# A change to a kernel

A Trainium2 kernel in raw Bass. Each change is traced through the code before it is run; then its result is given, and at the end why.

## The inputs

From the reference program:

~~~python
kernel_name = 'mk_gnn_resnorm_d1_gnn_r32_ce6c53'
~~~

The reference program's inputs, by name, type and shape:

~~~text
x: float32 [3125, 128]
src: int32 [53125]
dst: int32 [53125]
edge_attr_64: float32 [53125, 64]
L0_gnn_u: float32 [1, 4]
L0_gnn_W1: float32 [192, 128]
L0_gnn_b1: float32 [128]
L0_gnn_g1: float32 [128]
L0_gnn_be1: float32 [128]
L0_gnn_W2: float32 [256, 256]
L0_gnn_b2: float32 [256]
L0_gnn_g2: float32 [256]
L0_gnn_be2: float32 [256]
L0_gnn_Wl: float32 [256, 128]
L0_gnn_bl: float32 [128]
~~~

## The kernel

This version passes the check below. Parts that the changes do not touch are left out, as marked.

~~~python
from contextlib import ExitStack
import concourse.bass as bass
from concourse import mybir
F32 = mybir.dt.float32
BF16 = mybir.dt.bfloat16
I32 = mybir.dt.int32
ALU = mybir.AluOpType
ACT = mybir.ActivationFunctionType
AX_X = mybir.AxisListType.X
P = 128
EPS = 1e-5
TINY = 1e-20
TILES = 4
GROUP = TILES * P
U = 4
KEEP = 3
WIN = 64
BEYOND = 64
WIDE = 256
def gnn_kernel(nc, x, src, dst, ea, W1, b1, g1, be1, W2, b2, g2, be2, Wl, bl, out):
    N, F = x.shape
    E, FE = ea.shape
    H2 = W2.shape[1] // P
    NT = 25
    PN = N // NT
    NG = (E + GROUP - 1) // GROUP
    NI = NG // U
    assert F == P and FE * 2 == P and NT * PN == N and NG == NI * U and H2 == 2
    LAST = E - (NG - 1) * GROUP
    LP = LAST // TILES
    LR = LAST - LP * TILES
    PAD = N
    YROWS = 25 * P
    NB = (N + WIDE) // WIDE
    NAGG = NB * WIDE
    assert NAGG >= N + WIN and NI % 2 == 0
    CH = 4 * PN
    CHUNKS = [(c, min(CH, N - c)) for c in range(0, N, CH)]
    NC = len(CHUNKS)
    DVE_MEAN = 2
    DVE_RELU = 6
    BATCH = [(t, min(4, NT - t)) for t in range(0, NT, 4)]
    DVE_NORM = [int(3 <= b < len(BATCH) - 1) for b in range(len(BATCH))]
    POOL_Z = list(range(1, len(BATCH) - 1))
    XLOADS = [BATCH[0:1], BATCH[1:2], BATCH[2:4], BATCH[4:]]
    YSAVES = [BATCH[0:2], BATCH[2:4], BATCH[4:6], BATCH[6:]]
    ytab = nc.dram_tensor("ytab", (YROWS, F), F32, kind="Internal").ap()
    h2x_dram = nc.dram_tensor("h2x_dram", (NT, P, H2 * PN), F32, kind="Internal").ap()
    spill = nc.dram_tensor("spill", (NI, P, TILES * F), F32, kind="Internal").ap()
    rc_dram = nc.dram_tensor("rc_dram", (N,), F32, kind="Internal").ap()
    hot_dram = nc.dram_tensor("hot_dram", (NI, P, U * TILES * WIN), BF16, kind="Internal").ap()
    ctx = ExitStack()
    with ctx:
        def sb(name, shape, dt=F32):
            return ctx.enter_context(nc.sbuf_tensor(name, shape, dt))
        def pb(name, shape):
            return ctx.enter_context(nc.psum_tensor(name, shape, F32))
        def sem(name):
            return ctx.enter_context(nc.semaphore(name))
        GF = TILES * F
# ... lines 61 to 74 left out
        srci = sb("srci", [P, TILES, NG], I32)
# ... lines 76 to 88 left out
        RCN = NI // 2 - 5
        RCP = (N - 1) // RCN // 8 * 8
        XTP = NT // RCN
        NODEIN = 16 * ((H2 + 1) * (RCN + 1) + 3 + 3 * H2)
        TAB = 16 * (len(YSAVES) + 1)
        ghot = work2[:, :, :].rearrange("p q w -> p (q w)")
        wsum = srci[:, :, :].rearrange("p j g -> p (j g)").bitcast(F32)[:, 0:U * WIN].rearrange(
            "p (q w) -> p q w", q=U)
        giota = hotb[:, :, :].rearrange("p q w -> p (q w)").bitcast(F32)
        at = NI * KEEP * GF
        def tail(n):
            nonlocal at
            at -= n
            return res[:, at:at + n]
# ... lines 103 to 114 left out
        def head(n):
            nonlocal near
            near += n
            return res[:, near - n:near]
# ... lines 119 to 135 left out
        mv2 = head(2 * H2)
        assert H2 * N + NT * F + (H2 + H2 + 1) * P <= 9 * KEEP * GF and near <= (NI - 3) * KEEP * GF
        w2x = agg[:, 0:H2 * P]
        h2x = agg[:, H2 * P:H2 * P + H2 * PN]
        assert NT == NI - 1 and all((i + 1) * KEEP * GF <= NI * KEEP * GF - N + i * PN for i in range(NT))
        psT = [pb(f"psT{i}", [P, 512]) for i in range(2)]
        psH = [pb(f"psH{i}", [P, GF]) for i in range(2)]
        psC = [pb(f"psC{i}", [P, GF]) for i in range(2)]
        psS = pb("psS", [P, 512])
        psX = pb("psX", [P, 512])
        psA = [psH[0], psH[1], psC[0], psC[1]]
        negu = psX[:, 0:F].unsqueeze(1).broadcast_to([P, TILES, F])
        BANK = [psT[0], psT[1], psS] + psA
        s_x = [sem(f"x_loaded{k}") for k in range(len(XLOADS))]
# ... lines 150 to 157 left out
        s_dv = sem("dve_chain")
        s_rowf = sem("rows_as_float")
        s_rowt = sem("rows_turned")
        s_idx = sem("indices_ready")
        s_xps = sem("x_turned_psum")
        s_xt = sem("xt_ready")
        s_yps = sem("y_psum")
        s_ysb = sem("y_ready")
        s_zr = sem("zeros_ready")
        s_tab = sem("table_written")
        x_ps = sem("w2_x_psum")
        x_out = sem("w2_x_copied")
        x_saved = sem("w2_x_saved")
        ea_loaded = [sem(f"ea_loaded{i}") for i in range(2)]
        ea_turned = sem("ea_turned")
        eat_ready = sem("eat_ready")
        prod_ready = sem("ea_product_ready")
        gathered = [sem(f"gathered{i}") for i in range(U)]
        h_ready = sem("h_ready")
        sq_ready = sem("sq_ready")
        h_summed = sem("h_summed")
        sq_summed = sem("sq_summed")
        s_folded = sem("sums_folded")
        spilled = sem("spilled")
        hotb_ready = sem("hotb_ready")
        cnt_ps = sem("cnt_psum_ready")
        cnt_added = sem("cnt_added")
        s_set = sem("memory_preset")
        s_bn1 = sem("bn1_chain")
        s_sqrt1 = sem("bn1_sqrt")
        s_uin = sem("diag_u_ready")
        s_ups = sem("u_spread")
        reload = sem("group_back")
        slot_passed = sem("slot_passed")
        hot_saved = sem("hot_saved")
        hot_back = [sem(f"hot_back{i}") for i in range(2)]
        sums_over = sem("sums_over")
# ... lines 195 to 227 left out
        s_z = sem("z_ready")
# ... lines 229 to 240 left out
        def c(i, n=1):
            return col[:, i:i + n]
        def resg(i, q):
            return res[:, bass.ds((i * KEEP + q) * GF, GF)]
        def slot(i, q):
            return resg(i, q) if q < KEEP else away
        def sq_fold(k):
            return sq[:, 0, k * F:(k + 1) * F]
        def tiles(g):
            return g.rearrange("p (j f) -> p j f", j=TILES)
        def first(i, q, back_by):
            return isinstance(i, int) and U * i + q < back_by
        def normalise(act, b, zv, zov):
            t0, n = BATCH[b]
            act.wait_ge(s_ln, b + 1)
            for t in range(t0, t0 + n - DVE_NORM[b]):
                act.activation(zov[:, t, :], zv[:, t, :], ACT.Identity, bias=nm3[0:PN, t:t + 1],
                               scale=rs3[0:PN, t:t + 1]).then_inc(s_zo, 1)
        def counts_out(q):
            q.dma_start(cntc[0:PN, :], cnt[0:1, 0:N]).then_inc(s_cc, 16)
        def counts_to_dram(q):
            q.wait_ge(s_rc, 2)
            q.dma_start(rc_dram.rearrange("(p t) -> p t", t=NT), cntc[0:PN, :]).then_inc(s_rcd, 16)
        def counts_back(q, k):
            q.dma_start(cnt[:, bass.ds(k * RCP, RCP)], rc_dram[bass.ds(k * RCP, RCP)].partition_broadcast(P)
                        ).then_inc(s_rcb, 16)
        def last_counts_back(q):
            q.dma_start(cnt[:, RCN * RCP:N], rc_dram[RCN * RCP:N].partition_broadcast(P)).then_inc(s_rcb, 16)
        def invert_counts(dve):
            dve.wait_ge(s_cc, 16)
            dve.tensor_scalar(cntc[0:PN, :], cntc[0:PN, :], 1.0, None, ALU.max).then_inc(s_rc, 1)
            dve.wait_ge(s_rc, 1)
            dve.reciprocal(cntc[0:PN, :], cntc[0:PN, :]).then_inc(s_rc, 1)
        def general(dve, resg):
# ... lines 275 to 283 left out
            dve.tensor_tensor(loc[:, :, :], loc[:, :, :],
                              psT[0][:, 0:NG].unsqueeze(1).broadcast_to([P, TILES, NG]), ALU.add).then_inc(g_iota, 1)
            with dve.Fori(0, NI) as i:
                for q in range(U):
# ... lines 288 to 294 left out
                    with dve.Fori(0, NB) as b:
# ... lines 296 to 300 left out
                        dve.wait_ge(g_hot, NB * g + b + 1)
                        dve.tensor_scalar(now, now, float(WIDE), None, ALU.add).then_inc(g_iota, 1)
                        dve.wait_ge(g_summed, NB * g + b + 1)
                        a = agg[:, bass.ds(b * WIDE, WIDE)]
                        n = cnt[:, bass.ds(b * WIDE, WIDE)]
                        dve.tensor_tensor(a, a, psH[0][:, 0:WIDE], ALU.add)
                        dve.tensor_tensor(n, n, psH[1][:, 0:WIDE], ALU.add).then_inc(g_added, 1)
                        dve.wait_ge(g_added, NB * g + b + 1)
            none = res[:, NI * KEEP * GF - NAGG:NI * KEEP * GF]
# ... lines 310 to 319 left out
        def _(sp):
            def load_lists():
                sp.wait_ge(s_rowset, 1)
                for r, d in ((srow, src), (drow, dst)):
                    sp.dma_start(r[0:NG - 1, :].bitcast(I32),
                                  d[0:(NG - 1) * GROUP].rearrange("(g e) -> g e", e=GROUP)).then_inc(s_rows, 16)
                    sp.dma_start(r[NG - 1:NG, 0:LAST].bitcast(I32),
                                  d[(NG - 1) * GROUP:E].rearrange("(g e) -> g e", g=1)).then_inc(s_rows, 16)
# ... lines 328 to 350 left out
            def load_ea(i, q):
                if not first(i, q, 2):
                    sp.wait_ge(ea_turned, U * i + q - 1)
                s = ea_loaded[q % 2]
                sp.dma_start(ear[:, q % 2, :],
                             ea[bass.ds((i * U + q) * GROUP, GROUP), :].rearrange(
                                 "(p j) f -> p (j f)", j=TILES)).then_inc(s, 16)
# ... lines 358 to 381 left out
            sp.dma_start(ear[LP + 1:P, 1, :],
                         zr[n1:n1 + n2].rearrange("(p f) -> p f", f=TILES * FE)).then_inc(s, 16)
            sp.wait_ge(spilled, 16 * NI)
            sp.wait_ge(hot_saved, 16 * NI)
            sp.wait_ge(s_folded, 3)
            wide = sp.value_load(rowi[0:1, 0:1], min_val=0, max_val=N)
            def load_hot(i, par):
                sp.dma_start((hotb, hotb2)[par][:, :, :].rearrange("p q w -> p (q w)"),
                             hot_dram[bass.ds(i, 1), :, :].rearrange("a p w -> (a p) w")
                             ).then_inc(hot_back[par], 16)
            def load_back(i):
                sp.wait_ge(m_ready, U * i + 1)
                sp.sem_inc(slot_passed, 1)
                sp.wait_ge(reload, 16 * (i + 1))
                sp.sem_inc(slot_passed, 1)
                sp.dma_start(resg(i, 0), spill[bass.ds(i + 1, 1), :, :].rearrange("a p f -> (a p) f")
                             ).then_inc(reload, 16)
            h2v = h2.rearrange("p (h t c) -> p h t c", h=H2, t=NT)
            xnv2 = xn[0:PN, :].rearrange("p (t f) -> p t f", t=NT)
            def load_nodes(k, half):
                for h in range(H2 if half == 0 else 0):
                    sp.dma_start(h2v[:, h, bass.ds(k * XTP, XTP), :],
                                 h2x_dram[bass.ds(k * XTP, XTP), :, h * PN:(h + 1) * PN].rearrange("t p c -> p t c")
                                 ).then_inc(s_nodein, 16)
                if half == 1:
                    sp.dma_start(xnv2[:, bass.ds(k * XTP, XTP), :],
                                 x[bass.ds(k * XTP * PN, XTP * PN), :].rearrange("(t p) f -> p t f", p=PN)
                                 ).then_inc(s_nodein, 16)
                    counts_back(sp, k)
            def load_rest():
                last_counts_back(sp)
                for h in range(H2):
                    sp.dma_start(h2v[:, h, RCN * XTP:NT, :],
                                 h2x_dram[RCN * XTP:NT, :, h * PN:(h + 1) * PN].rearrange("t p c -> p t c")
                                 ).then_inc(s_nodein, 16)
                sp.dma_start(xnv2[:, RCN * XTP:NT, :],
                             x[RCN * XTP * PN:N, :].rearrange("(t p) f -> p t f", p=PN)).then_inc(s_nodein, 16)
            def load_weights():
                sp.dma_start(w2, W2[F:2 * F, :]).then_inc(s_nodein, 16)
                sp.dma_start(wl.rearrange("p (k c) -> p k c", k=H2), Wl.rearrange("(k p) c -> p k c", k=H2)
                             ).then_inc(s_nodein, 16)
                sp.dma_start(blr[0:PN, :], bl.partition_broadcast(PN)).then_inc(s_nodein, 16)
            with sp.If(wide < WIN):
                load_hot(0, 0)
                sp.dma_start(back, spill[0, :, :]).then_inc(reload, 16)
# ... lines 427 to 430 left out
                def load_step(i, par):
                    sp.wait_ge(hotf_ready, U * (i - 1))
                    sp.sem_inc(slot_passed, 1)
                    load_hot(i, par)
                    load_back(i - 1)
# ... lines 436 to 438 left out
                sp.wait_ge(s_rcd, 16)
                with sp.Fori(2, 5) as k:
                    for par in range(2):
                        load_step(2 * k + par, par)
                load_weights()
                with sp.Fori(5, NI // 2) as k:
                    for par in range(2):
                        load_step(2 * k + par, par)
                        load_nodes(k - 5, par)
                load_rest()
            with sp.Else():
                sp.dma_start(back, spill[0, :, :]).then_inc(g_back, 16)
                with sp.Fori(1, NI) as i:
                    sp.wait_ge(g_m, U * i)
                    sp.sem_inc(slot_passed, 1)
                    sp.dma_start(back, spill[bass.ds(i, 1), :, :].rearrange("a p f -> (a p) f")
                                 ).then_inc(g_back, 16)
                sp.wait_ge(g_m, NG)
# ... lines 457 to 459 left out
                sp.wait_ge(s_rcd, 16)
                with sp.Fori(0, RCN) as k:
                    for half in range(2):
                        load_nodes(k, half)
# ... lines 464 to 475 left out
        def _(pool):
            pool.memset(srow.bitcast(I32), PAD)
            pool.memset(drow.bitcast(I32), PAD).then_inc(s_rowset, 1)
            pool.memset(ident[:, :], 0.0).then_inc(s_pool, 1)
            pool.wait_ge(s_pool, 1)
            pool.affine_select(out=ident[:, :], in_=ident[:, :], compare_op=ALU.not_equal, fill=1.0, base=0,
                               pattern=[[-1, P]], channel_multiplier=1).then_inc(s_ident, 1)
            pool.memset(zeros, 0.0).then_inc(s_zr, 1)
            pool.iota(iota[:, :], [[1, WIN]], base=0, channel_multiplier=0,
                      allow_small_or_imprecise_dtypes=True)
            pool.memset(onesb[:, :], 1.0)
            pool.memset(ones[:, :], 1.0)
            pool.memset(epsc[:, :], EPS)
            pool.memset(cnt[:, :], 0.0)
            pool.drain().then_inc(s_set, 1)
            pool.wait_ge(s_tab, TAB)
            pool.wait_ge(s_idx, 1)
            def gather(i, q):
                g = U * i + q
                if g >= U:
                    pool.wait_ge(h_ready, g - U + 1)
                if q == KEEP and i:
                    pool.wait_ge(spilled, 16 * i)
                    pool.wait_ge(sq_ready, g - U + 1)
                    pool.wait_ge(h_summed, g - U + 1)
                if i == NI - 1 and q == 0:
                    pool.wait_ge(x_ps, NT)
                rows = res[:, (i * KEEP + q) * GF:(i * KEEP + q + 1) * GF] if q < KEEP else away
                for j in range(TILES):
                    pool.indirect_dma_start(
                        rows[:, j * F:(j + 1) * F], None, ytab,
                        bass.IndirectOffsetOnAxis(ap=srci[:, j, g:g + 1], axis=0)
                    ).then_inc(gathered[q], 16)
            for i in range(NI):
                for q in range(U):
                    gather(i, q)
            def add_window(i, q):
                g = U * i + q
                base = nc.values_load(basei[0:1, bass.ds(g, 1)], engines=(mybir.EngineType.Pool,), min_val=0,
                                      max_val=N, skip_runtime_bounds_check_because="dst holds node numbers")
                pool.wait_ge(wsum_ready, g + 1)
                if not first(i, q, 1):
                    pool.wait_ge(agg_added, g)
                w = agg[:, bass.ds(base, WIN)]
                pool.tensor_tensor(w, w, wsum[:, q, :], ALU.add).then_inc(agg_added, 1)
            wide = pool.value_load(rowi[0:1, 0:1], min_val=0, max_val=N)
            pool.wait_ge(agg_set, 2)
            pool.tensor_scalar(agg[:, :], agg[:, :], c(C_U), -1.0, ALU.mult, ALU.mult).then_inc(agg_set, 1)
            pool.wait_ge(agg_set, 3)
            with pool.If(wide < WIN):
                for i in range(2):
                    for q in range(U):
                        add_window(i, q)
                with pool.Fori(1, NI // 2) as k:
                    for i in (2 * k, 2 * k + 1):
                        for q in range(U):
# ... lines 532 to 541 left out
            for t in range(NT):
                rows = xn[0:PN, t * F:(t + 1) * F]
                last = pool.tensor_tensor(rows, rows, blr[0:PN, :], ALU.add)
            last.then_inc(s_bl, 1)
            pool.wait_ge(s_bl, 2)
            for b in POOL_Z:
                t0, n = BATCH[b]
                zb = z[0:PN, t0 * F:(t0 + n) * F]
                pool.wait_ge(s_relu, b + 1)
                pool.tensor_tensor(zb, zb, xn[0:PN, t0 * F:(t0 + n) * F], ALU.add).then_inc(s_z, 1)
        @block.tensor
        def _(pe):
            pe.wait_ge(s_ident, 1)
            def turn_lists():
                pe.wait_ge(s_rowf, 2)
                for k, r in enumerate((srowf, drowf)):
                    rv = r[0:NG, :].rearrange("g (p j) -> g j p", j=TILES)
                    for j in range(TILES):
                        last = pe.transpose((psS, psX)[k][:, j * NG:(j + 1) * NG], rv[:, j, :], ident[0:NG, 0:NG])
                    last.then_inc(s_rowt, 1)
                pe.transpose(psT[0][0:1, 0:NG], rowst[0:NG, 0:1], ident[0:NG, 0:NG])
                pe.transpose(psT[1][0:1, 0:NG], rowst[0:NG, 2:3], ident[0:NG, 0:NG]).then_inc(s_rowt, 1)
            xv = xn0[0:PN, :].rearrange("p (t f) -> p t f", t=NT)
            xtv = xt0.rearrange("f (p t) -> f t p", t=NT)
            def turn_x(b):
                t0, n = BATCH[b]
                pe.wait_ge(s_x[next(k for k, part in enumerate(XLOADS) if BATCH[b] in part)], 16)
                if b >= 2:
                    pe.wait_ge(s_xt, b - 1)
                for t in range(n):
                    last = pe.transpose(psC[b % 2][:, t * PN:(t + 1) * PN], xv[:, t0 + t, :], ident[0:PN, 0:PN])
                last.then_inc(s_xps, 1)
            LISTS = len(BATCH) - 1
            turn_x(0)
            for b, (t0, n) in enumerate(BATCH):
                if b + 1 < len(BATCH):
                    turn_x(b + 1)
                pe.wait_ge(s_xt, b + 1)
                if b == 0:
                    pe.wait_ge(s_wsgn, 1)
                if b == LISTS:
                    turn_lists()
                if b >= 2:
                    pe.wait_ge(s_ysb, b - 1)
                for t in range(n):
                    last = pe.matmul(psH[b % 2][0:PN, t * F:(t + 1) * F], xtv[:, t0 + t, :], w1x[:, :],
                                     start=True, stop=True)
                last.then_inc(s_yps, 1)
            pe.wait_ge(s_idx, 1)
            pe.wait_ge(s_set, 1)
            pe.wait_ge(s_wsgn, 2)
            def product(i, q):
                g = U * i + q
                pe.wait_ge(ea_loaded[q % 2], 16 * (2 * i + q // 2 + 1) if not (isinstance(i, int) and g == NG - 1)
                           else 16 * (2 * i + q // 2 + 4))
                if not first(i, q, 2):
                    pe.wait_ge(eat_ready, g - 1)
                for b in range(2):
                    last = pe.transpose(psT[q % 2][:, b * P:(b + 1) * P], ear[:, q % 2, b * P:(b + 1) * P], ident[:, :])
                last.then_inc(ea_turned, 1)
                pe.wait_ge(eat_ready, g + 1)
                if not first(i, q, 2):
                    pe.wait_ge(h_ready, g - 1)
                for b in range(2):
                    last = pe.matmul(psH[q % 2][:, b * 2 * F:(b + 1) * 2 * F], eat[:, q % 2, b * P:(b + 1) * P],
                                     w1e[:, :, :].rearrange("p a f -> p (a f)"), start=True, stop=True)
                last.then_inc(prod_ready, 1)
            def counts(i, q):
                g = U * i + q
                pe.wait_ge(hotb_ready, g + 1)
                if not first(i, q, 2):
                    pe.wait_ge(cnt_added, g - 1)
                for j in range(TILES):
                    last = pe.matmul(psC[q % 2][:, 0:WIN], onesb[:, :], hotb[:, q, j * WIN:(j + 1) * WIN],
                                     start=(j == 0), stop=(j == TILES - 1))
                last.then_inc(cnt_ps, 1)
            def x_product(i):
                pe.wait_ge(cnt_added, U * i + 1)
                for h in range(H2):
                    last = pe.matmul(psC[0][:, h * PN:(h + 1) * PN], w2x[:, h * P:(h + 1) * P],
                                     xt0[:, bass.ds(i * PN, PN)], start=True, stop=True)
                last.then_inc(x_ps, 1)
            def edge_step(i):
                turned_out = not (isinstance(i, int) and i == NI - 1)
                for q in range(U):
                    product(i, q)
                    if q == 2 and turned_out:
                        pe.wait_ge(x_out, i + 1)
                    counts(i, q)
                    if q == 1 and turned_out:
                        x_product(i)
            edge_step(0)
            with pe.Fori(1, NI - 1) as i:
                edge_step(i)
            edge_step(NI - 1)
            for k in range(2):
                pe.wait_ge(s_folded, k + 1)
                last = pe.matmul(psT[0][:, k:k + 1], sq_fold(k), ones[:, :], start=True, stop=True)
            last.then_inc(s_folded, 1)
            pe.wait_ge(s_uin, 1)
            pe.matmul(psX[:, 0:F], work[:, 3, F:2 * F], work[:, 3, 0:F], start=True, stop=True).then_inc(s_ups, 1)
            wide = pe.value_load(rowi[0:1, 0:1], min_val=0, max_val=N)
            def window_sum(i, q):
                g = U * i + q
                pe.wait_ge(m_ready, g + 1)
                pe.wait_ge(hotf_ready, g + 1)
                if not first(i, q, 4):
                    pe.wait_ge(wsum_ready, g - 3)
                for j in range(TILES):
                    n = min(WIN + BEYOND, (TILES - j) * WIN)
                    last = pe.matmul(psA[q][:, 0:n], mx[:, q, j * F:(j + 1) * F], hotf[:, q, j * WIN:j * WIN + n],
                                     start=(j == 0), stop=(j == TILES - 1))
                last.then_inc(summed, 1)
            pe.wait_ge(cnt_added, NG)
            with pe.If(wide < WIN):
                for q in range(U):
                    window_sum(0, q)
                with pe.Fori(1, NI) as i:
                    for q in range(U):
                        window_sum(i, q)
            with pe.Else():
                pe.wait_ge(g_base, 1)
                pe.matmul(psT[0][:, 0:NG], work[0:1, 3, F:2 * F], work[0:1, 2, 0:NG], start=True,
                          stop=True).then_inc(g_base, 1)
                with pe.Fori(0, NG) as g:
                    with pe.Fori(0, NB) as b:
                        pe.wait_ge(g_m, g + 1)
                        pe.wait_ge(g_hot, NB * g + b + 1)
                        for j in range(TILES):
                            pe.matmul(psH[0][:, 0:WIDE], mx[:, 0, j * F:(j + 1) * F], ghot[:, j * WIDE:(j + 1) * WIDE],
                                      start=(j == 0), stop=(j == TILES - 1))
                        for j in range(TILES):
                            last = pe.matmul(psH[1][:, 0:WIDE], work[:, 3, F:2 * F],
                                             ghot[:, j * WIDE:(j + 1) * WIDE], start=(j == 0), stop=(j == TILES - 1))
                        last.then_inc(g_summed, 1)
            pe.wait_ge(s_w2s, 1)
            for h in range(H2):
                last = pe.matmul(psX[:, 2 * F + h:2 * F + h + 1], w2[:, h * P:(h + 1) * P], c(C_U), start=True,
                                 stop=True)
            last.then_inc(s_w2s, 1)
# ... lines 682 to 700 left out
                    for h in range(H2):
                        n0 = h * N + (t0 + t) * PN
                        last = pe.matmul(o, h2r[:, n0:n0 + PN], wl[:, h * F:(h + 1) * F], start=(h == 0),
                                         stop=(h == H2 - 1))
                last.then_inc(s_ops, 1)
        @block.scalar
        def _(act):
            act.dma_start(w1x[:, :], W1[0:F, :]).then_inc(s_w1x, 16)
            act.dma_start(gbc, g1.partition_broadcast(P)).then_inc(s_w1x, 16)
            for b, (t, n) in enumerate(BATCH):
                act.wait_ge(s_yps, b + 1)
                act.activation(ysb[0:PN, t * F:(t + n) * F], psH[b % 2][0:PN, 0:n * F], ACT.Copy).then_inc(s_ysb, 1)
            def turned(i, q):
                g = U * i + q
                act.wait_ge(ea_turned, g + 1)
                if not first(i, q, 2):
                    act.wait_ge(prod_ready, g - 1)
                act.activation(eat[:, q % 2, :], psT[q % 2][:, 0:2 * P], ACT.Copy).then_inc(eat_ready, 1)
            def squares(i, q):
                g = U * i + q
                act.wait_ge(h_ready, g + 1)
                if q == KEEP:
                    act.dma_start(spill[bass.ds(i, 1), :, :].rearrange("a p f -> (a p) f"), away).then_inc(spilled, 16)
                elif q == KEEP - 1:
                    act.wait_ge(hotb_ready, U * i + U)
                    act.dma_start(hot_dram[bass.ds(i, 1), :, :].rearrange("a p w -> (a p) w"),
                                  hotb[:, :, :].rearrange("p q w -> p (q w)")).then_inc(hot_saved, 16)
                if not first(i, q, 2):
                    act.wait_ge(sq_summed, g - 1)
                act.activation(sq[:, q % 2, :], slot(i, q), ACT.Square).then_inc(sq_ready, 1)
            def x_product_out(i):
                act.wait_ge(x_ps, i + 1)
                if not (isinstance(i, int) and i == 0):
                    act.wait_ge(x_saved, 16 * i)
                act.activation(h2x, psC[0][:, 0:H2 * PN], ACT.Copy).then_inc(x_out, 1)
                act.wait_ge(x_out, i + 1)
                act.dma_start(h2x_dram[bass.ds(i, 1), :, :].rearrange("a p c -> (a p) c"), h2x).then_inc(x_saved, 16)
            def edge_step(i):
                for q in range(U):
                    if q < U - 1:
                        turned(i, q + 1)
                    elif not (isinstance(i, int) and i == NI - 1):
                        turned(i + 1, 0)
                    squares(i, q)
                    if q == 1 and not (isinstance(i, int) and i == NI - 1):
                        x_product_out(i)
            act.wait_ge(s_idx, 1)
            turned(0, 0)
            edge_step(0)
            act.wait_ge(s_tab, TAB)
            with act.Fori(1, NI - 1) as i:
                edge_step(i)
            edge_step(NI - 1)
            act.wait_ge(s_bn1, 4)
            act.activation(c(C_SD), c(C_V), ACT.Sqrt).then_inc(s_sqrt1, 1)
            wide = act.value_load(rowi[0:1, 0:1], min_val=0, max_val=N)
            def hot_rows(i, q, par, uses):
                g = U * i + q
                if q == 0:
                    act.wait_ge(hot_back[par], 16 * uses)
                if not first(i, q, 4):
                    act.wait_ge(summed, g - 3)
                act.activation(hotf[:, q, :], (hotb, hotb2)[par][:, q, :], ACT.Copy).then_inc(hotf_ready, 1)
            def window_out(i, q):
                g = U * i + q
                act.wait_ge(summed, g + 1)
                if not first(i, q, 4):
                    act.wait_ge(agg_added, g - 3)
                act.activation(wsum[:, q, :], psA[q][:, 0:WIN], ACT.Copy).then_inc(wsum_ready, 1)
            def spread_step(i, par, uses):
                for q in range(U):
                    hot_rows(i, q, par, uses)
                    if q >= 2:
                        window_out(i, q - 2)
                    elif not (isinstance(i, int) and i == 0):
                        window_out(i - 1, q + 2)
            act.wait_ge(prod_ready, NG)
            with act.If(wide < WIN):
                for par in range(2):
                    spread_step(par, par, 1)
                with act.Fori(1, NI // 2) as k:
                    for par in range(2):
                        spread_step(2 * k + par, par, k + 1)
# ... lines 784 to 800 left out
            def relu(n):
                c0, cw = CHUNKS[n]
                for h in range(H2 if n >= DVE_RELU else 1):
                    act.activation(h2r[:, h * N + c0:h * N + c0 + cw], h2[:, h * N + c0:h * N + c0 + cw], ACT.Relu,
                                   bias=colh[:, 12 + h:13 + h], scale=colh[:, 10 + h:11 + h]).then_inc(s_h2r, 1)
# ... lines 806 to 815 left out
        def _(dve):
            chain = [0]
            def link(ins):
                chain[0] += 1
                ins.then_inc(s_dv, 1)
                dve.wait_ge(s_dv, chain[0])
            dve.memset(w1e[:, :, :], 0.0).then_inc(s_w, 1)
            dve.wait_ge(s_w1x, 32)
            link(dve.tensor_scalar(sgn, gbc, 0.0, 2.0, ALU.is_ge, ALU.mult))
            link(dve.tensor_scalar(sgn, sgn, -1.0, None, ALU.add))
            dve.tensor_tensor(w1x[:, :], w1x[:, :], sgn, ALU.mult).then_inc(s_wsgn, 1)
            xtv = xt0.rearrange("f (p t) -> f t p", t=NT)
            def turned_x(b):
                t0, n = BATCH[b]
                dve.wait_ge(s_xps, b + 1)
                dve.tensor_copy(xtv[:, t0:t0 + n, :], psC[b % 2][:, 0:n * PN].rearrange("f (t p) -> f t p", t=n)
                                ).then_inc(s_xt, 1)
# ... lines 833 to 835 left out
            dve.tensor_copy(srowf[0:NG, :], srow[0:NG, :].bitcast(I32))
            link(dve.tensor_copy(drowf[0:NG, :], drow[0:NG, :].bitcast(I32)))
            turned_x(2)
            dve.tensor_reduce(rowst[0:NG, 0:1], drowf[0:NG, :], AX_X, ALU.min)
            turned_x(3)
            link(dve.tensor_reduce(rowst[0:NG, 1:2], drowf[0:NG, :], AX_X, ALU.max))
            turned_x(4)
            dve.tensor_scalar(drowf[0:NG, :], drowf[0:NG, :], rowst[0:NG, 0:1], None, ALU.subtract).then_inc(s_rowf, 1)
# ... lines 844 to 846 left out
            dve.wait_ge(s_rowt, 3)
            link(dve.tensor_copy(srci[:, :, :].rearrange("p j g -> p (j g)"), psS[:, 0:TILES * NG]))
            dve.wait_ge(s_cols, 16 * 6)
            for a in range(2):
                last = dve.tensor_tensor(w1e[:, a, :], w1e[:, a, :], sgn, ALU.mult)
            last.then_inc(s_wsgn, 1)
            dve.tensor_copy(loc[:, :, :].rearrange("p j g -> p (j g)"), psX[:, 0:TILES * NG])
            link(dve.tensor_reduce(rowc[0:1, 0:1], psT[1][0:1, 0:NG], AX_X, ALU.max))
            dve.tensor_copy(rowi[0:1, 0:1], rowc[0:1, 0:1])
            link(dve.tensor_copy(basei[0:1, :], psT[0][0:1, 0:NG]))
            dve.memset(col[:, C_M:C_M + 1], 0.0).then_inc(s_idx, 1)
            def onehot_b(i, q):
                g = U * i + q
                if not first(i, q, 4):
                    dve.wait_ge(cnt_ps, g - 3)
                    dve.wait_ge(hot_saved, 16 * i)
                dve.tensor_tensor(hotb[:, q, :].rearrange("p (j w) -> p j w", j=TILES),
                                  iota[:, :].unsqueeze(1).broadcast_to([P, TILES, WIN]),
                                  loc[:, :, bass.ds(g, 1)].broadcast_to([P, TILES, WIN]), ALU.is_equal).then_inc(hotb_ready, 1)
            def add_counts(i, q):
                g = U * i + q
                base = dve.value_load(basei[0:1, bass.ds(g, 1)], min_val=0, max_val=N)
                dve.wait_ge(cnt_ps, g + 1)
                if not first(i, q, 1):
                    dve.wait_ge(cnt_added, g)
                w = cnt[:, bass.ds(base, WIN)]
                dve.tensor_tensor(w, w, psC[q % 2][:, 0:WIN], ALU.add).then_inc(cnt_added, 1)
            def make_h(i, q):
                g = U * i + q
                dve.wait_ge(prod_ready, g + 1)
                dve.wait_ge(gathered[q], 64 * (i + 1))
                dve.tensor_tensor(slot(i, q), psH[q % 2][:, :], slot(i, q), ALU.add).then_inc(h_ready, 1)
            def sum_h(i, q):
                g = U * i + q
                dve.wait_ge(h_ready, g + 1)
                if not first(i, q, 1):
                    dve.wait_ge(h_summed, g)
                dve.tensor_tensor(psS[:, :], slot(i, q), psS[:, :], ALU.add).then_inc(h_summed, 1)
            def sum_sq(i, q):
                g = U * i + q
                dve.wait_ge(sq_ready, g + 1)
                if not first(i, q, 1):
                    dve.wait_ge(sq_summed, g)
                dve.tensor_tensor(psX[:, :], sq[:, q % 2, :], psX[:, :], ALU.add).then_inc(sq_summed, 1)
            def fold(k, ps):
                dve.tensor_reduce(sq_fold(k), ps[:, :].rearrange("p (j f) -> p f j", j=TILES), AX_X, ALU.add
                                  ).then_inc(s_folded, 1)
            def edge_step(i):
                for q in range(U):
                    make_h(i, q)
                    if q < U - 1:
                        onehot_b(i, q + 1)
                    elif not (isinstance(i, int) and i == NI - 1):
                        onehot_b(i + 1, 0)
                    sum_h(i, q)
                    add_counts(i, q)
                    if isinstance(i, int) and U * i + q == NG - 1:
                        dve.wait_ge(h_summed, NG)
                        dve.wait_ge(sq_summed, NG - 1)
                        fold(0, psS)
                    sum_sq(i, q)
            dve.wait_ge(s_set, 1)
            dve.wait_ge(s_idx, 1)
            link(dve.tensor_scalar(c(C_AG), c(C_G), 0.0, 2.0, ALU.is_ge, ALU.mult))
            link(dve.tensor_scalar(c(C_AG), c(C_AG), -1.0, None, ALU.add))
            link(dve.tensor_tensor(c(C_B1), c(C_B1), c(C_AG), ALU.mult))
            link(dve.tensor_tensor(c(C_AG), c(C_G), c(C_AG), ALU.mult))
            link(dve.tensor_scalar(c(C_AG), c(C_AG), TINY, None, ALU.max))
            link(dve.reciprocal(c(C_T), c(C_AG)))
            link(dve.tensor_tensor(c(C_T), c(C_T), c(C_BE), ALU.mult))
            onehot_b(0, 0)
            dve.memset(psS[:, :], 0.0)
            dve.memset(psX[:, :], 0.0)
            edge_step(0)
            with dve.Fori(1, NI - 1) as i:
                edge_step(i)
            edge_step(NI - 1)
            def mark_edgeless(half):
                if half == 0:
                    dve.wait_ge(x_saved, 16 * NT)
                cut = slice(half * NAGG // 2, (half + 1) * NAGG // 2)
                dve.tensor_scalar(agg[:, cut], cnt[:, cut], 0.0, None, ALU.is_equal).then_inc(agg_set, 1)
            dve.wait_ge(cnt_added, NG)
            dve.wait_ge(sq_summed, NG)
            fold(1, psX)
            mark_edgeless(0)
            def bn(ins):
                bnc[0] += 1
                ins.then_inc(s_bn1, 1)
                dve.wait_ge(s_bn1, bnc[0])
            bnc = [0]
# ... lines 938 to 940 left out
            bn(dve.tensor_tensor(c(C_V), c(C_Q), c(C_V), ALU.subtract))
            bn(dve.tensor_scalar(c(C_V), c(C_V), 0.0, EPS, ALU.max, ALU.add))
            bn(dve.tensor_tensor(c(C_M), c(C_M), c(C_B1), ALU.add))
            bn(dve.tensor_tensor(c(C_M), c(C_B1), c(C_M), ALU.subtract))
            dve.wait_ge(s_sqrt1, 1)
            bn(dve.scalar_tensor_tensor(out=c(C_U), in0=c(C_T), scalar=c(C_SD), in1=c(C_M), op0=ALU.mult,
                                        op1=ALU.add))
            dve.wait_ge(spilled, 16 * NI)
            dve.tensor_scalar(work[:, 3, 0:F], ident[:, :], c(C_U), -1.0, ALU.mult, ALU.mult)
            dve.memset(work[:, 3, F:2 * F], 1.0).then_inc(s_uin, 1)
# ... lines 951 to 954 left out
            def maxes(i, q):
                g = U * i + q
                if not first(i, q, 4):
                    dve.wait_ge(summed, g - 3)
                if q < KEEP:
                    hin = resg(i, q)
                else:
                    dve.wait_ge(reload, 16 * (i + 1))
                    hin = back if isinstance(i, int) and i == 0 else resg(i - 1, 0)
                dve.tensor_tensor(tiles(mx[:, q, :]), tiles(hin), negu, ALU.max).then_inc(m_ready, 1)
            def sum_step(i):
                for q in range(U):
                    maxes(i, q)
            wide = dve.value_load(rowi[0:1, 0:1], min_val=0, max_val=N)
            with dve.If(wide < WIN):
                sum_step(0)
                sum_step(1)
                invert_counts(dve)
                with dve.Fori(2, NI) as i:
                    sum_step(i)
            with dve.Else():
                general(dve, resg)
            dve.wait_ge(s_nodein, NODEIN)
# ... lines 978 to 984 left out
            for n, (c0, cw) in enumerate(CHUNKS):
                for h in range(H2):
                    k = H2 * n + h
                    dve.wait_ge(s_h2ps, k + 1)
                    hc = h2[:, h * N + c0:h * N + c0 + cw]
                    dve.tensor_tensor(hc, BANK[k % len(BANK)][:, 0:cw], hc, ALU.add).then_inc(s_h2, 1)
                dve.wait_ge(s_h2, H2 * n + 1)
                dve.bn_stats(bsv[:, n, :], h2[:, c0:c0 + cw]).then_inc(s_h2st, 1)
            dve.wait_ge(s_w2s, 2)
            dve.tensor_tensor(k2[:, 4:6], k2[:, 4:6], psX[:, 2 * F:2 * F + H2], ALU.add)
            dve.wait_ge(s_h2st, NC)
            dve.bn_aggr(mv2[:, 0:2], bs2)
            dve.wait_ge(s_sm2, 2 * NC)
            link(dve.tensor_reduce(mv2[:, 2:4], sm2.rearrange("p (k n) -> p k n", k=2), AX_X, ALU.add))
            link(dve.tensor_scalar(mv2[:, 2:4], mv2[:, 2:4], 1.0 / N, None, ALU.mult))
            link(dve.tensor_tensor(colh[:, 6:7], mv2[:, 2:3], mv2[:, 2:3], ALU.mult))
            bn2 = [0]
            def b2n(ins):
                bn2[0] += 1
                ins.then_inc(s_bn2, 1)
                dve.wait_ge(s_bn2, bn2[0])
            mvv = mv2.rearrange("p (h k) -> p h k", k=2)
            b2n(dve.tensor_tensor(mv2[:, 3:4], mv2[:, 3:4], colh[:, 6:7], ALU.subtract))
            b2n(dve.tensor_scalar(colh[:, 6:8], mvv[:, :, 1], 0.0, EPS, ALU.max, ALU.add))
            b2n(dve.tensor_tensor(colh[:, 14:16], mvv[:, :, 0], k2[:, 4:6], ALU.add))
            link(dve.tensor_tensor(colh[:, 14:16], k2[:, 4:6], colh[:, 14:16], ALU.subtract))
# ... lines 1011 to 1034 left out
            def out_max(b):
                t0, n = BATCH[b]
                dve.wait_ge(s_ops, b + 1)
                dve.tensor_tensor(zv[:, t0:t0 + n, :],
                                  BANK[b % 4][0:PN, 0:n * F].rearrange("p (t f) -> p t f", t=n),
                                  nbl[0:PN, :].unsqueeze(1).broadcast_to([PN, n, F]), ALU.max).then_inc(s_relu, 1)
                if b not in POOL_Z:
                    zb = z[0:PN, t0 * F:(t0 + n) * F]
                    dve.wait_ge(s_relu, b + 1)
                    dve.tensor_tensor(zb, zb, xn[0:PN, t0 * F:(t0 + n) * F], ALU.add).then_inc(s_zd, 1)
            def row_stats(b):
                t0, n = BATCH[b]
                if b in POOL_Z:
                    dve.wait_ge(s_z, POOL_Z.index(b) + 1)
                else:
                    dve.wait_ge(s_zd, b + 1 - sum(k < b for k in POOL_Z))
                for t in range(t0, t0 + n):
                    ins = dve.bn_stats(b3[:, t, :], zv[:, t, :])
                ins.then_inc(s_rst, 1)
            def join_stats(b):
                t0, n = BATCH[b]
                dve.wait_ge(s_rst, b + 1)
                for t in range(t0, t0 + n):
                    ins = dve.bn_aggr(m3[:, t, :], b3[:, t, :])
                ins.then_inc(s_rag, 1)
            def rstd(b):
                t0, n = BATCH[b]
                dve.wait_ge(s_sqrt3, b + 1)
                dve.reciprocal(rs3[0:PN, t0:t0 + n], rs3[0:PN, t0:t0 + n]).then_inc(s_rs, 1)
            def shift(b):
                t0, n = BATCH[b]
                dve.wait_ge(s_rs, b + 1)
                dve.scalar_tensor_tensor(out=nm3[0:PN, t0:t0 + n], in0=m3[:, t0:t0 + n, 0], scalar=-1.0,
                                         in1=rs3[0:PN, t0:t0 + n], op0=ALU.mult, op1=ALU.mult).then_inc(s_ln, 1)
            zov = zo[0:PN, :].rearrange("p (t f) -> p t f", t=NT)
            def norm_last(b):
                t = sum(BATCH[b]) - 1
                if DVE_NORM[b]:
                    dve.wait_ge(s_ln, b + 1)
                    dve.tensor_scalar(zov[:, t, :], zv[:, t, :], rs3[0:PN, t:t + 1], nm3[0:PN, t:t + 1], ALU.mult,
                                      ALU.add).then_inc(s_zod, 1)
            dve.wait_ge(s_bl, 2)
            NBT = len(BATCH)
# ... lines 1078 to 1085 left out
_INS = ['x', 'src', 'dst', 'edge_attr_64', 'L0_gnn_W1', 'L0_gnn_b1', 'L0_gnn_g1', 'L0_gnn_be1', 'L0_gnn_W2',
        'L0_gnn_b2', 'L0_gnn_g2', 'L0_gnn_be2', 'L0_gnn_Wl', 'L0_gnn_bl']
def kernel(**inputs):
# ... lines 1089 to 1093 left out
    for name in _INS:
        a = np.ascontiguousarray(inputs[name])
        arrays[f"in_{name}"] = a
        args.append(nc.dram_tensor(f"in_{name}", a.shape, mybir.dt.from_np(a.dtype), kind="ExternalInput").ap())
    shape = inputs['x'].shape
    args.append(nc.dram_tensor("out_dram", shape, F32, kind="ExternalOutput").ap())
# ... lines 1100 to 1103 left out
~~~

## The check

Each version is built for the chip and then run in the instruction-level simulator with its race detector on. The run must end, and the outputs must be finite and agree with the reference within bounds. A version can fail by a data race, a semaphore race, a deadlock, NaN or inf, wrong values, a read of memory that it has not written, or a refusal by the build. The simulator fills memory that was never written with NaN and refuses most reads of bytes that still belong to an earlier tile.

## Change 1, to the kernel above

~~~diff
--- before.py
+++ after.py
@@ -173,7 +173,7 @@
         eat_ready = sem("eat_ready")
         prod_ready = sem("ea_product_ready")
         gathered = [sem(f"gathered{i}") for i in range(U)]
-        h_ready = sem("h_ready")
+        z_ready = sem("z_ready_in_slot")
         sq_ready = sem("sq_ready")
         h_summed = sem("h_summed")
         sq_summed = sem("sq_summed")
@@ -493,18 +493,13 @@
             def gather(i, q):
                 g = U * i + q
                 if g >= U:
-                    pool.wait_ge(h_ready, g - U + 1)
-                if q == KEEP and i:
-                    pool.wait_ge(spilled, 16 * i)
-                    pool.wait_ge(sq_ready, g - U + 1)
                     pool.wait_ge(h_summed, g - U + 1)
-                if i == NI - 1 and q == 0:
-                    pool.wait_ge(x_ps, NT)
+                pool.wait_ge(z_ready, g + 1)
                 rows = res[:, (i * KEEP + q) * GF:(i * KEEP + q + 1) * GF] if q < KEEP else away
                 for j in range(TILES):
                     pool.indirect_dma_start(
                         rows[:, j * F:(j + 1) * F], None, ytab,
-                        bass.IndirectOffsetOnAxis(ap=srci[:, j, g:g + 1], axis=0)
+                        bass.IndirectOffsetOnAxis(ap=srci[:, j, g:g + 1], axis=0), compute_op=ALU.add
                     ).then_inc(gathered[q], 16)
             for i in range(NI):
                 for q in range(U):
@@ -590,7 +585,7 @@
             pe.wait_ge(s_idx, 1)
             pe.wait_ge(s_set, 1)
             pe.wait_ge(s_wsgn, 2)
-            def product(i, q):
+            def turn(i, q):
                 g = U * i + q
                 pe.wait_ge(ea_loaded[q % 2], 16 * (2 * i + q // 2 + 1) if not (isinstance(i, int) and g == NG - 1)
                            else 16 * (2 * i + q // 2 + 4))
@@ -599,9 +594,11 @@
                 for b in range(2):
                     last = pe.transpose(psT[q % 2][:, b * P:(b + 1) * P], ear[:, q % 2, b * P:(b + 1) * P], ident[:, :])
                 last.then_inc(ea_turned, 1)
+            def product(i, q):
+                g = U * i + q
                 pe.wait_ge(eat_ready, g + 1)
                 if not first(i, q, 2):
-                    pe.wait_ge(h_ready, g - 1)
+                    pe.wait_ge(z_ready, g - 1)
                 for b in range(2):
                     last = pe.matmul(psH[q % 2][:, b * 2 * F:(b + 1) * 2 * F], eat[:, q % 2, b * P:(b + 1) * P],
                                      w1e[:, :, :].rearrange("p a f -> p (a f)"), start=True, stop=True)
@@ -624,15 +621,28 @@
             def edge_step(i):
                 turned_out = not (isinstance(i, int) and i == NI - 1)
                 for q in range(U):
-                    product(i, q)
+                    if q + 2 < U:
+                        product(i, q + 2)
+                    elif turned_out:
+                        product(i + 1, q + 2 - U)
+                    if q + 3 < U:
+                        turn(i, q + 3)
+                    elif turned_out:
+                        turn(i + 1, q + 3 - U)
                     if q == 2 and turned_out:
                         pe.wait_ge(x_out, i + 1)
                     counts(i, q)
                     if q == 1 and turned_out:
                         x_product(i)
+            turn(0, 0)
+            turn(0, 1)
+            product(0, 0)
+            turn(0, 2)
+            product(0, 1)
             edge_step(0)
-            with pe.Fori(1, NI - 1) as i:
+            with pe.Fori(1, NI - 2) as i:
                 edge_step(i)
+            edge_step(NI - 2)
             edge_step(NI - 1)
             for k in range(2):
                 pe.wait_ge(s_folded, k + 1)
@@ -716,9 +726,20 @@
                 if not first(i, q, 2):
                     act.wait_ge(prod_ready, g - 1)
                 act.activation(eat[:, q % 2, :], psT[q % 2][:, 0:2 * P], ACT.Copy).then_inc(eat_ready, 1)
+            def part(i, q):
+                g = U * i + q
+                act.wait_ge(prod_ready, g + 1)
+                if q == KEEP and not (isinstance(i, int) and i == 0):
+                    act.wait_ge(spilled, 16 * i)
+                    act.wait_ge(sq_ready, g - U + 1)
+                    act.wait_ge(h_summed, g - U + 1)
+                if isinstance(i, int) and i == NI - 1 and q == 0:
+                    act.wait_ge(x_ps, NT)
+                act.sem_inc(slot_passed, 1)
+                act.activation(slot(i, q), psH[q % 2][:, :], ACT.Copy).then_inc(z_ready, 1)
             def squares(i, q):
                 g = U * i + q
-                act.wait_ge(h_ready, g + 1)
+                act.wait_ge(gathered[q], 64 * (i + 1))
                 if q == KEEP:
                     act.dma_start(spill[bass.ds(i, 1), :, :].rearrange("a p f -> (a p) f"), away).then_inc(spilled, 16)
                 elif q == KEEP - 1:
@@ -727,6 +748,7 @@
                                   hotb[:, :, :].rearrange("p q w -> p (q w)")).then_inc(hot_saved, 16)
                 if not first(i, q, 2):
                     act.wait_ge(sq_summed, g - 1)
+                act.sem_inc(slot_passed, 1)
                 act.activation(sq[:, q % 2, :], slot(i, q), ACT.Square).then_inc(sq_ready, 1)
             def x_product_out(i):
                 act.wait_ge(x_ps, i + 1)
@@ -736,20 +758,30 @@
                 act.wait_ge(x_out, i + 1)
                 act.dma_start(h2x_dram[bass.ds(i, 1), :, :].rearrange("a p c -> (a p) c"), h2x).then_inc(x_saved, 16)
             def edge_step(i):
+                over = isinstance(i, int) and i == NI - 1
                 for q in range(U):
-                    if q < U - 1:
-                        turned(i, q + 1)
-                    elif not (isinstance(i, int) and i == NI - 1):
-                        turned(i + 1, 0)
                     squares(i, q)
+                    if q + 2 < U:
+                        part(i, q + 2)
+                    elif not over:
+                        part(i + 1, q + 2 - U)
+                    if q + 3 < U:
+                        turned(i, q + 3)
+                    elif not over:
+                        turned(i + 1, q + 3 - U)
                     if q == 1 and not (isinstance(i, int) and i == NI - 1):
                         x_product_out(i)
             act.wait_ge(s_idx, 1)
             turned(0, 0)
+            turned(0, 1)
+            part(0, 0)
+            turned(0, 2)
+            part(0, 1)
             edge_step(0)
             act.wait_ge(s_tab, TAB)
-            with act.Fori(1, NI - 1) as i:
+            with act.Fori(1, NI - 2) as i:
                 edge_step(i)
+            edge_step(NI - 2)
             edge_step(NI - 1)
             act.wait_ge(s_bn1, 4)
             act.activation(c(C_SD), c(C_V), ACT.Sqrt).then_inc(s_sqrt1, 1)
@@ -871,14 +903,9 @@
                     dve.wait_ge(cnt_added, g)
                 w = cnt[:, bass.ds(base, WIN)]
                 dve.tensor_tensor(w, w, psC[q % 2][:, 0:WIN], ALU.add).then_inc(cnt_added, 1)
-            def make_h(i, q):
-                g = U * i + q
-                dve.wait_ge(prod_ready, g + 1)
+            def sum_h(i, q):
+                g = U * i + q
                 dve.wait_ge(gathered[q], 64 * (i + 1))
-                dve.tensor_tensor(slot(i, q), psH[q % 2][:, :], slot(i, q), ALU.add).then_inc(h_ready, 1)
-            def sum_h(i, q):
-                g = U * i + q
-                dve.wait_ge(h_ready, g + 1)
                 if not first(i, q, 1):
                     dve.wait_ge(h_summed, g)
                 dve.tensor_tensor(psS[:, :], slot(i, q), psS[:, :], ALU.add).then_inc(h_summed, 1)
@@ -893,13 +920,12 @@
                                   ).then_inc(s_folded, 1)
             def edge_step(i):
                 for q in range(U):
-                    make_h(i, q)
                     if q < U - 1:
                         onehot_b(i, q + 1)
                     elif not (isinstance(i, int) and i == NI - 1):
                         onehot_b(i + 1, 0)
+                    add_counts(i, q)
                     sum_h(i, q)
-                    add_counts(i, q)
                     if isinstance(i, int) and U * i + q == NG - 1:
                         dve.wait_ge(h_summed, NG)
                         dve.wait_ge(sq_summed, NG - 1)
@@ -916,7 +942,7 @@
             link(dve.tensor_tensor(c(C_T), c(C_T), c(C_BE), ALU.mult))
             onehot_b(0, 0)
             dve.memset(psS[:, :], 0.0)
-            dve.memset(psX[:, :], 0.0)
+            link(dve.memset(psX[:, :], 0.0))
             edge_step(0)
             with dve.Fori(1, NI - 1) as i:
                 edge_step(i)
~~~

### Trace

1. The hunks in order.
 - Semaphores: `h_ready` gives way to `z_ready`, named "z_ready_in_slot".
 - Pool `gather`: waits `h_summed` and `z_ready`, drops the waits on `spilled`, `sq_ready` and `x_ps`, and adds with `compute_op=ALU.add`.
 - PE: `product` is split into `turn` and `product`, which run three and two groups ahead; touches psT, psH, ear, eat. The last two steps are unrolled.
 - ACT: new `part` copies psH to the slot. `squares` waits `gathered[q]`. Extra `sem_inc(slot_passed, 1)`. The order changes.
 - DVE: `make_h` is gone, `sum_h` waits `gathered[q]`, `add_counts` moves ahead of `sum_h`, and the psX memset is linked.

2. Names. `s_z = sem("z_ready")` exists, but the new string is "z_ready_in_slot" and the variable is distinct. No printed line still uses `h_ready`. `part`, `turn` and `z_ready` are all defined before use.

3. Sizes. `NT == NI - 1` gives NI = 26 and NG = 104. GF = 512, so res has 26*3*512 = 39936 columns and group i holds 1536 of them.

4. Start of PE and ACT. PE: turn 0, turn 1, product 0, turn 2, product 1, then step 0 with product 2, turn 3, counts 0. ACT: turned 0, turned 1, part 0, turned 2, part 1, then squares 0, part 2, turned 3. Turn 2 needs `eat_ready` 1 (turned 0). Product 1 needs `eat_ready` 2. Turned 2 needs `prod_ready` 1 (product 0). Product 2 needs `eat_ready` 3 and `z_ready` 1. Turn 3 needs `eat_ready` 2. Every producer stands earlier on the other queue, so there is no cycle.

5. Middle trip, group g. PE step g issues product g+2 (`eat_ready` g+3 comes from turned g+2 in ACT step g-1; `z_ready` g+1 from part g in ACT step g-2) and turn g+3 (`eat_ready` g+2). ACT step g needs `gathered` for g. Pool's gather g needs part g and `h_summed` g-3, which is sum_h g-4. DVE step g needs gather g for `sum_h` and squares g for `sum_sq`. Squares g needs `sq_summed` g-1, which is DVE step g-2. Nothing points forward.

6. Could the added `part` waits at q = 3 close a cycle? Part (i,3) sits in ACT step (i,1) and waits `h_summed` 4i, the sum of (i-1,3). DVE reaches it after counts (i-1,3), which PE issues after product (i,1) and turn (i,2). Those need `z_ready` 4i (part (i-1,3)) and `eat_ready` 4i+1 (turned (i,0)), both earlier on ACT. DVE's `onehot_b(i,0)` needs `hot_saved` 16i, issued in squares (i-1,2), also earlier. The spill of i-1 was issued in squares (i-1,3). No cycle.

7. x product. PE at (i,1) waits `cnt_added` 4i+1. `add_counts(i,0)` now precedes `sum_h`, so it comes no later than before. ACT's `x_product_out(i)` ends step (i,1), and PE needs `x_out` i+1 only at q = 2, after product (i+1,0), whose `eat_ready` 4i+5 is given by turned (i+1,0) earlier in ACT step (i,1). No cycle.

8. Last trips. The loops on PE and ACT stop at 23, then 24 and 25 are Python integers. Part (25,0) is called from `edge_step(24)` at q = 2, so `isinstance(i, int) and i == NI - 1` holds and the `x_ps` 25 wait is emitted. `x_product(24)` is issued at PE (24,1), and ACT already saw it in `x_product_out(24)`. Turn (25,3) is called from `edge_step(25)` q = 0 with integer i, so it takes the `+ 4` count for the padded last group. Products and turns past 103 are skipped by `turned_out` and `over`. Totals are 104 of each.

9. PSUM. psH[g%2] is overwritten by product g+2 after `z_ready` g+1, the completed read of part g. psT[g%2] is overwritten by turn g+2 after `eat_ready` g+1. Does the window phase write psH[1] before part 103 has read it? `window_sum` waits `m_ready`, and `maxes` follows DVE's `sq_summed` NG, which follows squares 103, gather 103 and `z_ready` 104. The early `cnt_added` NG is therefore not the only guard. The Else branch has `g_m`; `general` is partly left out.

10. Slots. Part writes, `z_ready` reaches Pool, the accumulate DMA runs, and `gathered` at 64(i+1) reaches DVE and ACT. The four DMAs of a group cover disjoint columns `j * F`, so no accumulate meets another on the same bytes. The Trainium skill's DMA page allows accumulation only on the GpSimd queue, where these are issued; data is fp32 on both sides, so nothing is cast.

11. Can a wait on `gathered[q]` be met by other increments? Gather (i+1,q) needs `z_ready` of part g+4 in ACT step g+2, after ACT passed its own wait in squares g, and `h_summed` of sum_h g. Both waiters have passed the full count first.

12. `away` reuse: part (i,3) waits `spilled` 16i, `sq_ready` and `h_summed` for (i-1,3), covering all three readers. No reader was lost when the waits moved from Pool, since Pool now waits `z_ready` behind them.

13. Old data under res. Part 0 and part 1 write columns 0 to 1023 before `s_tab` is known to ACT. Staging buffers come from `tail`, which counts down from 39936, though the allocations are left out. From squares 0 on, `gathered[0]` implies TAB, as Pool waits it first. xt0 occupies the last N columns; the assert with i = 24 keeps group i off columns of products not yet issued, and ACT has seen `x_ps` through `x_out` work. It holds.

14. `slot_passed` is raised by SP and now ACT; no printed line waits on it, so unordered increments cannot satisfy a wait.

15. DVE. The psX memset is linked, its count follows `chain`, and all later links are generated after it, so values stay in step. psS was memset just before on the same queue, and `sum_h(0,0)` comes after that wait and others. `fold(0, psS)` waits `h_summed` NG and `sq_summed` NG-1 before writing sq slot 0, whose last user is square 102.

16. Values: z plus the gathered row is the same two-term fp32 sum as before, with padding rows handled alike.

17. Weighing: no certain fault appears. The riskiest new access is the accumulate gather onto a slot that ACT has just written, closed by `pool.wait_ge(z_ready, g + 1)`. Remaining doubt lies in the hidden aliases of the first two slots and of `away`. The forecast is a pass.

Verdict before the run: it passes the check (chance of passing: 83 in 100).

### Result

The version passed the check. It also gave the right result on a Trainium2 chip.

## Why change 1 passed

A near version failed with a data race:

~~~text
RaceCondition: Single-core race (core 0)
READ(psS) without proper synchronization with prior op WRITE(psS) which is DVE instruction #34, but this READ is only synchronized with DVE instructions through #33.
Prior Instruction I-3296 : DVE Memset out=[dt.float32@psS_set:[[512, 128], [1, 512]]] mode=Const constant=0 
Current Instruction I-3315 : DVE TensorTensor wait:S[gathered0]>=64 out=[dt.float32@psS_set:[[512, 128], [1, 512]]] in=[dt.float32@res_set:[[39936, 128], [1, 512]], dt.float32@psS_set:[[512, 128], [1, 512]]] op=AluOpType.add  update:S[h_summed]++1
~~~

From that version to this one (the hunks that bear on the fault; 7 others are left out):

~~~diff
--- before.py
+++ after.py
@@ -924,5 +943,5 @@
             onehot_b(0, 0)
             dve.memset(psS[:, :], 0.0)
-            dve.memset(psX[:, :], 0.0)
+            link(dve.memset(psX[:, :], 0.0))
             edge_step(0)
             with dve.Fori(1, NI - 1) as i:
~~~

The easiest place to break is the first read of psS. Before the change, `sum_h` waited `h_ready`, raised by `make_h` on DVE after both memsets, so that wait also covered `dve.memset(psS[:, :], 0.0)`. The change deletes `make_h`, and `sum_h(0, 0)` now waits `gathered[q]`, which Pool's DMAs raise from ACT's part and says nothing about DVE's memset.

The near version shows this: I-3315, waiting `S[gathered0]>=64`, reads psS while DVE is "only synchronized" through #33, and the memset I-3296 is #34. The earlier waits do not help. `add_counts(0, 0)` waits `cnt_ps`, which follows `hotb_ready` of `onehot_b(0, 0)`, issued just before the memset; that is likely the #33.

This version writes `link(dve.memset(psX[:, :], 0.0))`. Its increment and wait on `s_dv` cover the psX memset and the psS memset ahead of it on the same in-order queue. The deciding rule comes from the message: a same-engine read needs a wait reaching its writer, or an explicit drain between them. The Trainium skill's VectorE page agrees that queue order alone does not make such a read safe, but measures one intervening DVE op as enough; several stand between here, so harm from the near version on a chip is unlikely (not run).

The accumulate gather holds by `pool.wait_ge(z_ready, g + 1)`.

The trace in hindsight. The forecast was right. Step 15 decided it by placing `sum_h(0,0)` after the linked wait, but it did not say that the removed `make_h` had covered psS, nor that its "and others" do not reach the memset; the last step named another access as the riskiest.

Step 6 is false: for product (i,1) and turn (i,2) it gives "eat_ready 4i+1 (turned (i,0))". Product (i,1) waits `eat_ready` 4i+2, from turned (i,1) in ACT step (i-1,2), still earlier, so there is still no cycle.

Step 13 rested on left-out aliases. The pass settles for the simulator, and the chip's right result supports, that the first slots and `away` hold.

To carry over. When a same-engine step whose semaphore later reads waited on is removed, and they now wait on another queue, check that some remaining wait still covers that engine's initial memsets of the accumulators.
